# Reworking the final combine: token-major y rows in DRAM, eight blocks shared out between diagonal matmuls and a scale-and-add path, and a new finishing order

A Trainium2 kernel in raw Bass, reviewed for correctness before it was run.

## The reference

~~~python
import numpy as np
import jax
import jax.numpy as jnp
def _softmax(x, axis=-1):
    return jax.nn.softmax(x, axis=axis)
def _gelu(x):
    return jax.nn.gelu(x, approximate=True)
def _silu(x):
    return jax.nn.silu(x)
def _sigmoid(x):
    return jax.nn.sigmoid(x)
def _layernorm(x, axis=-1, eps=1e-05):
    m = jnp.mean(x, axis=axis, keepdims=True)
    v = jnp.var(x, axis=axis, keepdims=True)
    return (x - m) / jnp.sqrt(v + eps)
def _scatter_add(tgt, idx, src, axis=0):
    return tgt.at[idx].add(src)
def _segment_sum(src, seg, n):
    return jax.ops.segment_sum(src, seg, n)
kernel_name = 'mk_adaln_d1_jaxref_r8_8e65b1'
def setup_inputs(seed: int=0):
    np.random.seed(seed)
    _w = jnp.asarray
    def _L0_attn_setup():
        import jax, jax.numpy as jnp
        import numpy as np
        B, N, D, H = (4, 512, 128, 16)
        HD = D // H
        EPS_NORM = 1e-12
        EPS_LN = 1e-05
        def _silu(x):
            return x * jax.nn.sigmoid(x)
        def _simple_gla(q, k, v, f):
            qT = jnp.moveaxis(q, 1, 0)
            kT = jnp.moveaxis(k, 1, 0)
            vT = jnp.moveaxis(v, 1, 0)
            fT = jnp.moveaxis(f, 1, 0)
            def step(S, inp):
                qt, kt, vt, ft = inp
                S = jnp.exp(ft)[..., None, None] * S + kt[..., :, None] * vt[..., None, :]
                o = jnp.einsum('bhk,bhkv->bhv', qt, S)
                return (S, o)
            S0 = jnp.zeros((q.shape[0], q.shape[2], q.shape[3], v.shape[3]), q.dtype)
            _, o = jax.lax.scan(step, S0, (qT, kT, vT, fT))
            return jnp.moveaxis(o, 0, 1)
        key = jax.random.key(seed)
        ks = jax.random.split(key, 9)
        s = 0.02
        return {'x': jax.random.normal(ks[0], (B, N, D), jnp.float32), 'Wq': jax.random.normal(ks[1], (D, D), jnp.float32) * s, 'Wk': jax.random.normal(ks[2], (D, D), jnp.float32) * s, 'Wv': jax.random.normal(ks[3], (D, D), jnp.float32) * s, 'Wf': jax.random.normal(ks[4], (H, D), jnp.float32) * s, 'Wg1': jax.random.normal(ks[5], (HD, D), jnp.float32) * s, 'Wg2': jax.random.normal(ks[6], (D, HD), jnp.float32) * s, 'ln_w': jnp.ones((D,), jnp.float32), 'Wo': jax.random.normal(ks[7], (D, D), jnp.float32) * s}
    _L0_attn_in = _L0_attn_setup()
    def _L0_ffn_setup():
        import jax, jax.numpy as jnp
        import numpy as np
        B, S, DIM = (2, 256, 128)
        HID = 256
        E, NSH, TOPK = (8, 2, 2)
        def _ffn(x, w1, w2, w3):
            return jax.nn.silu(x @ w1.T) * (x @ w3.T) @ w2.T
        key = jax.random.key(seed)
        ks = jax.random.split(key, 8)
        sc = 0.02
        return {'x': jax.random.normal(ks[0], (B, S, DIM), jnp.float32), 'router_w': jax.random.normal(ks[1], (E, DIM), jnp.float32) * sc, 'expert_bias': jnp.zeros((E,), jnp.float32), 'w1': jax.random.normal(ks[2], (E, HID, DIM), jnp.float32) * sc, 'w3': jax.random.normal(ks[3], (E, HID, DIM), jnp.float32) * sc, 'w2': jax.random.normal(ks[4], (E, DIM, HID), jnp.float32) * sc, 'sw1': jax.random.normal(ks[5], (NSH, HID, DIM), jnp.float32) * sc, 'sw3': jax.random.normal(ks[6], (NSH, HID, DIM), jnp.float32) * sc, 'sw2': jax.random.normal(ks[7], (NSH, DIM, HID), jnp.float32) * sc}
    _L0_ffn_in = _L0_ffn_setup()
    _L0_c = _w((lambda *s: np.random.randn(*s).astype(np.float32) * 0.05)(4, 128))
    _L0_wmod = _w((lambda *s: np.random.randn(*s).astype(np.float32) * 0.05)(128, 6 * 128) * 128 ** (-0.5))
    _d = {'L0_attn_x': _L0_attn_in['x'], 'L0_attn_Wq': _L0_attn_in['Wq'], 'L0_attn_Wk': _L0_attn_in['Wk'], 'L0_attn_Wv': _L0_attn_in['Wv'], 'L0_attn_Wf': _L0_attn_in['Wf'], 'L0_attn_Wg1': _L0_attn_in['Wg1'], 'L0_attn_Wg2': _L0_attn_in['Wg2'], 'L0_attn_ln_w': _L0_attn_in['ln_w'], 'L0_attn_Wo': _L0_attn_in['Wo'], 'L0_ffn_router_w': _L0_ffn_in['router_w'], 'L0_ffn_expert_bias': _L0_ffn_in['expert_bias'], 'L0_ffn_w1': _L0_ffn_in['w1'], 'L0_ffn_w3': _L0_ffn_in['w3'], 'L0_ffn_w2': _L0_ffn_in['w2'], 'L0_ffn_sw1': _L0_ffn_in['sw1'], 'L0_ffn_sw3': _L0_ffn_in['sw3'], 'L0_ffn_sw2': _L0_ffn_in['sw2'], 'L0_c': _L0_c, 'L0_wmod': _L0_wmod}
    _x0 = _d['L0_attn_x']
    _d['L0_attn_x'] = jax.random.normal(jax.random.fold_in(jax.random.key(seed), 1), (4, 1024, 128), dtype=_x0.dtype)
    del _x0
    return _d
def reference(L0_attn_x, L0_attn_Wq, L0_attn_Wk, L0_attn_Wv, L0_attn_Wf, L0_attn_Wg1, L0_attn_Wg2, L0_attn_ln_w, L0_attn_Wo, L0_ffn_router_w, L0_ffn_expert_bias, L0_ffn_w1, L0_ffn_w3, L0_ffn_w2, L0_ffn_sw1, L0_ffn_sw3, L0_ffn_sw2, L0_c, L0_wmod):
    def _L0_attn_ref(x, Wq, Wk, Wv, Wf, Wg1, Wg2, ln_w, Wo):
        import jax, jax.numpy as jnp
        import numpy as np
        B, N, D, H = (4, 512, 128, 16)
        HD = D // H
        EPS_NORM = 1e-12
        EPS_LN = 1e-05
        def _silu(x):
            return x * jax.nn.sigmoid(x)
        def _simple_gla(q, k, v, f):
            qT = jnp.moveaxis(q, 1, 0)
            kT = jnp.moveaxis(k, 1, 0)
            vT = jnp.moveaxis(v, 1, 0)
            fT = jnp.moveaxis(f, 1, 0)
            def step(S, inp):
                qt, kt, vt, ft = inp
                S = jnp.exp(ft)[..., None, None] * S + kt[..., :, None] * vt[..., None, :]
                o = jnp.einsum('bhk,bhkv->bhv', qt, S)
                return (S, o)
            S0 = jnp.zeros((q.shape[0], q.shape[2], q.shape[3], v.shape[3]), q.dtype)
            _, o = jax.lax.scan(step, S0, (qT, kT, vT, fT))
            return jnp.moveaxis(o, 0, 1)
        b, n, d = x.shape
        q = _silu(x @ Wq.T).reshape(b, n, H, HD)
        k = _silu(x @ Wk.T).reshape(b, n, H, HD)
        v = _silu(x @ Wv.T).reshape(b, n, H, HD)
        f = jax.nn.log_sigmoid(x @ Wf.T)
        k = k / jnp.maximum(jnp.linalg.norm(k, axis=-1, keepdims=True), EPS_NORM)
        o = _simple_gla(q, k, v, f).reshape(b, n, d)
        gate = jax.nn.sigmoid(x @ Wg1.T @ Wg2.T)
        o = o * gate
        mu = jnp.mean(o, axis=-1, keepdims=True)
        xc = o - mu
        var = jnp.mean(xc * xc, axis=-1, keepdims=True)
        o = xc / jnp.sqrt(var + EPS_LN) * ln_w
        return o @ Wo.T
    def _L0_ffn_ref(x, router_w, expert_bias, w1, w3, w2, sw1, sw3, sw2):
        import jax, jax.numpy as jnp
        import numpy as np
        B, S, DIM = (2, 256, 128)
        HID = 256
        E, NSH, TOPK = (8, 2, 2)
        def _ffn(x, w1, w2, w3):
            return jax.nn.silu(x @ w1.T) * (x @ w3.T) @ w2.T
        bs, sl, d = x.shape
        xf = x.reshape(-1, d)
        shared = jnp.zeros_like(xf)
        for i in range(sw1.shape[0]):
            shared = shared + _ffn(xf, sw1[i], sw2[i], sw3[i])
        logits = xf @ router_w.T + expert_bias
        rw, sel = jax.lax.top_k(logits, TOPK)
        rw = jax.nn.softmax(rw.astype(jnp.float32), axis=-1).astype(x.dtype)
        onehot = jax.nn.one_hot(sel, E, dtype=x.dtype)
        combine = jnp.einsum('tk,tke->te', rw, onehot)
        def body(acc, ew):
            e1, e3, e2, cw = ew
            acc = acc + cw[:, None] * _ffn(xf, e1, e2, e3)
            return (acc, None)
        out, _ = jax.lax.scan(body, jnp.zeros_like(xf), (w1, w3, w2, combine.T))
        out = out + shared
        return out.reshape(bs, sl, -1)
    x = L0_attn_x
    mod = (_silu(L0_c) @ L0_wmod).reshape(L0_c.shape[0], 6, 1, -1)
    sa, ca, ga, sb, cb, gb = (mod[:, 0], mod[:, 1], mod[:, 2], mod[:, 3], mod[:, 4], mod[:, 5])
    ga = (2 * (ga >= 0) - 1) * jnp.maximum(jnp.abs(ga), 0.25)
    gb = (2 * (gb >= 0) - 1) * jnp.maximum(jnp.abs(gb), 0.25)
    h = _layernorm(x, axis=-1) * (1 + ca) + sa
    x = x + ga * _L0_attn_ref(h, L0_attn_Wq, L0_attn_Wk, L0_attn_Wv, L0_attn_Wf, L0_attn_Wg1, L0_attn_Wg2, L0_attn_ln_w, L0_attn_Wo)
    h = _layernorm(x, axis=-1) * (1 + cb) + sb
    x = x + gb * _L0_ffn_ref(h, L0_ffn_router_w, L0_ffn_expert_bias, L0_ffn_w1, L0_ffn_w3, L0_ffn_w2, L0_ffn_sw1, L0_ffn_sw3, L0_ffn_sw2)
    return x
_drawn_inputs = setup_inputs
def setup_inputs(seed=0):
    import zlib
    import numpy as np
    out = dict(_drawn_inputs(seed))
    spreads = {'L0_attn_ln_w': (1.0, 0.6), 'L0_ffn_expert_bias': (0.0, 0.8)}
    factors = {'L0_attn_Wf': 8.0,
     'L0_attn_Wg1': 8.0,
     'L0_attn_Wg2': 8.0,
     'L0_ffn_router_w': 8.0,
     'L0_ffn_w1': 8.0,
     'L0_ffn_w3': 8.0,
     'L0_ffn_w2': 8.0,
     'L0_ffn_sw1': 8.0,
     'L0_ffn_sw3': 8.0,
     'L0_ffn_sw2': 8.0}
    for name, (base, spread) in spreads.items():
        noise = np.random.default_rng([zlib.crc32(name.encode()), seed]).standard_normal(out[name].shape)
        drawn = base * np.exp(spread * noise) if base else spread * noise
        out[name] = jnp.asarray(drawn.astype(out[name].dtype))
    for name, factor in factors.items():
        out[name] = (out[name] * factor).astype(out[name].dtype)
    return out
~~~

## The kernel before

This version passed the check below.

Parts that the change does not touch are left out, as marked.

~~~python
from contextlib import ExitStack
import concourse.bass as bass
from concourse import mybir
ALU = mybir.AluOpType
ACT = mybir.ActivationFunctionType
AX = mybir.AxisListType
F32 = mybir.dt.float32
F32R = mybir.dt.float32r
I32 = mybir.dt.int32
U32 = mybir.dt.uint32
P = 128
TB = 512
NT = TB // P
RSQRT_SEED = 0x5F3759DF
def wait(eng, sem, value):
    if isinstance(value, int) and value <= 0:
        return
    eng.wait_ge(sem, value)
class Chain:
    def __init__(self, eng, sem, before):
        self.eng, self.sem, self.before, self.n = eng, sem, before, 0
    def __call__(self, ins):
        self.n += 1
        ins.then_inc(self.sem, 1)
        self.eng.wait_ge(self.sem, self.before + self.n)
def rsqrt(dve, link, y, x, t, s):
    link(dve.tensor_scalar(t.bitcast(I32), x.bitcast(I32), 1, None, ALU.logical_shift_right))
    link(dve.tensor_scalar(y.bitcast(I32), t.bitcast(I32), -1, RSQRT_SEED, ALU.mult, ALU.add))
    link(dve.tensor_tensor(t, x, y, ALU.mult))
    link(dve.scalar_tensor_tensor(t, t, -0.5, y, ALU.mult, ALU.mult))
    link(dve.scalar_tensor_tensor(y, t, 1.5, y, ALU.add, ALU.mult))
    root = 0.375 ** 0.5
    link(dve.scalar_tensor_tensor(t, x, root, y, ALU.mult, ALU.mult))
    link(dve.tensor_tensor(s, t, y, ALU.mult))
    link(dve.scalar_tensor_tensor(t, s, -1.25 / root, s, ALU.add, ALU.mult))
    link(dve.scalar_tensor_tensor(y, t, 1.875, y, ALU.add, ALU.mult))
RSQRT_STEPS = 9
U = 12
RING = 4
AHEAD, BEHIND = 2, 2
LOAD = 2
DIAG_LATE, KEEP = 4, 7
def build(nc, x, cmod, attw, wg12, w13T, w2T, bias, consts, ids, tiles, pads, H, out):
    B, N, D = x.shape
    HD = D // H
    NEXP = bias.shape[0]
    NFF = w13T.shape[1]
    NSH = NFF - NEXP
    HID = w13T.shape[2] // 2
    NB = B * N // TB
    BPB = N // TB
    NC = HID // P
    NF1 = NSH * NC
    NTOK = B * N
    REG = NTOK + P
    NTILE = tiles.shape[1] - NEXP
    TURNS = NTILE // U
    ROW = P + 1
    NQ = 2 * H
    assert NQ * HD // 2 == P
    assert D == P and NC == 2 and NEXP == 8 and NSH == 2 and HD == 8 and N % TB == 0
    assert NTILE % U == 0 and U % RING == 0 and NTILE >= 2 * NTOK // P + NEXP - 1 and TURNS >= 3
    h_dram = nc.dram_tensor("h_dram", [NEXP * REG + (NTILE - 2 * NTOK // P) * P, ROW], F32).ap()
    y_dram = nc.dram_tensor("y_dram", [2 * NTOK + pads.shape[0] * P, P], F32).ap()
    y_tiles = y_dram[0:2 * NTOK].rearrange("(n p) d -> p n d", p=P)
    x_tiles = x.rearrange("b (k t p) d -> (b k) p t d", t=NT, p=P)
    out_tiles = out.rearrange("b (k t p) d -> p (b k t) d", t=NT, p=P)
    with ExitStack() as ctx:
        def sb(name, shape, dt=F32):
            return ctx.enter_context(nc.sbuf_tensor(name, shape, dt))
        def sem(name):
            return ctx.enter_context(nc.semaphore(name))
        def parts(whole, *widths):
            ends = [sum(widths[:n + 1]) for n in range(len(widths))]
            return [whole[:, e - w:e] for e, w in zip(ends, widths)]
        consts_sb = sb("consts_sb", list(consts.shape))
        ident, head_ones, center, before, ones, mean_col, expert_no, keep, region = \
            parts(consts_sb, P, H, P, P, P, 1, NEXP, NB, NEXP)
        ids_sb = sb("ids_sb", [P, 2, NB * NT], I32)
        tiles_sb = sb("tiles_sb", [1, NTILE + NEXP])
        tile_no, one_row = tiles_sb[:, 0:NTILE], tiles_sb[:, NTILE:NTILE + NEXP]
        spread_v = sb("spread_v", [P, HD, P], F32R)
        gather_v = sb("gather_v", [P, 2, NQ])
# ... lines 84 to 124 left out
        NSQ = NT * H + 2 * NT
# ... lines 126 to 130 left out
        S = sb("S", [P, HD, TB])
# ... lines 132 to 154 left out
        G = G.rearrange("p (c n) -> p c n", n=TB)
# ... lines 156 to 182 left out
        ff = [ctx.enter_context(nc.psum_tensor(f"ff{n}", [P, TB], F32)) for n in range(4)]
        ybank = ctx.enter_context(nc.psum_tensor("ybank", [P, TB], F32))
        at = [ctx.enter_context(nc.psum_tensor(f"at{n}", [P, TB], F32)) for n in range(2)]
        obank = ctx.enter_context(nc.psum_tensor("obank", [P, TB], F32))
# ... lines 187 to 247 left out
        s_tanh = sem("s_tanh")
        s_wt = sem("s_wt")
        s_early = sem("s_early")
        s_pos = sem("s_pos")
# ... lines 252 to 260 left out
        s_shared = sem("s_shared")
        s_xsh = sem("s_xsh")
        s_wog = sem("s_wog")
        s_woc = sem("s_woc")
# ... lines 265 to 267 left out
        s_scan = [sem(f"s_scan{n}") for n in range(2)]
        s_tab = sem("s_tab")
        s_prow = sem("s_prow")
        s_table = sem("s_table")
        s_pad = sem("s_pad")
        s_trow = [sem(f"s_trow{u}") for u in range(U)]
        s_yrow = [sem(f"s_yrow{u}") for u in range(U)]
        s_tr = sem("s_tr")
        s_th = sem("s_th")
        s_staged = sem("s_staged")
        s_tf1 = sem("s_tf1")
        s_tsilu = sem("s_tsilu")
        s_tG = sem("s_tG")
        s_tf2 = sem("s_tf2")
        s_ty = sem("s_ty")
        s_yin = [sem(f"s_yin{b}") for b in range(NB)]
        s_diag = sem("s_diag")
        s_diag_late = sem("s_diag_late")
        s_sum = sem("s_sum")
        s_fin = sem("s_fin")
        s_out3 = sem("s_out3")
        s_store = sem("s_store")
        TGT_STEPS = 3
        RT_STEPS = 5
        block = ctx.enter_context(nc.Block())
        def on(f, b, *a):
            if 0 <= b < NB:
                f(b, *a)
        def half(v):
            return v % 2
        def scans(b, v):
            return HD // 2 * b + v // 2 + 1
        def squares(b):
            return (x_sq_end, t_sq_end, mu_end) if b == NB - 1 else (x_sq, t_sq, mu)
        def token_rows(b):
            return h2_spare if b == NB - 2 else h2
        def hidden(b, n):
            return (G[:, n, :] if b < NB - 1 else (qT, decay)[n // NC][:, n % NC, :])
        def pair_of(b, n):
            return (abank, bbank) if b > NB - 3 and n % 2 == 0 else (ff[0], ff[1])
        def down_bank(b):
            return obank if b == NB - 2 else ff[0]
        def wait_scatter(eng, b):
            if b >= 0:
                eng.wait_ge(s_scatter[b % 2], 16 * 2 * NT * (b // 2 + 1))
        def projected(b, n):
            return abank if b else (abank, bbank, at[1], obank, bbank)[n]
        ORDER = (1, 3, 2, 4, 0)
        def turns(eng, body):
            for q in range(TURNS):
                body(q, q == 0, q == TURNS - 1)
        def step(f, q, u, off, first, last):
            turn, slot = divmod(u + off, U)
            if not (first and turn < 0) and not (last and turn > 0):
                f(q + turn if turn else q, slot)
        def expert_numbers(j, engine):
            return nc.values_load_multi_w_load_instructions(
                tile_expert[0:1, bass.ds(j, LOAD * U)], engines=(engine,), min_val=0, max_val=NEXP - 1,
                skip_runtime_bounds_check_because="the table holds minima with NEXP - 1")[1]
        @block.sync
        def _(sp):
            sp.dma_start(xall[:, 0:NT, :], x_tiles[0]).then_inc(ld["x0"], 16)
            sp.dma_start(cmod_sb[:, :], cmod).then_inc(ld["mod"], 16)
            sp.dma_start(wg_sb[:, :], wg12).then_inc(ld["attw"], 16)
            sp.dma_start(attw_sb[:, :], attw).then_inc(ld["attw"], 16)
            sp.dma_start(consts_sb[:, :], consts).then_inc(ld["consts"], 16)
            sp.dma_start(xall[:, NT:2 * NT, :], x_tiles[1]).then_inc(ld["x1"], 16)
            for b in range(2, NB):
                sp.dma_start(xall[:, b * NT:(b + 1) * NT, :], x_tiles[b]).then_inc(ld["xrest"], 16)
            sp.dma_start(bias_sb[:, :], bias.partition_broadcast(P)).then_inc(ld["table"], 16)
            sp.dma_start(ids_sb[:, :, :], ids).then_inc(ld["table"], 16)
            sp.dma_start(tiles_sb[:, :], tiles).then_inc(ld["table"], 16)
            sp.dma_start(w13, w13T[:, 0:NSH, :]).then_inc(ld["w13"], 16)
            sp.dma_start(w2_sb[:, :, :, :], w2T).then_inc(ld["w2"], 16)
            sp.dma_start(w13_all[:, :, :], w13T[:, NSH:, :]).then_inc(ld["w13_all"], 16)
            sp.dma_start(h_dram[NEXP * REG:, :].rearrange("(n p) w -> n p w", p=P),
                         pads[NEXP:, :, :]).then_inc(s_pad, 16)
            sp.wait_ge(s_prow, 1)
            pad_rows = nc.values_load_multi_w_load_instructions(
                pad_row[0:1, :], engines=(mybir.EngineType.SP,), min_val=0, max_val=(NEXP - 1) * REG + NTOK,
                skip_runtime_bounds_check_because="a region holds NTOK rows and a tile more")[1]
            for e in range(NEXP):
                sp.dma_start(h_dram[bass.ds(pad_rows[e], P), :], pads[e, :, :]).then_inc(s_pad, 16)
            sp.wait_ge(s_table, 1)
            sp.wait_ge(s_pad, 16 * (NEXP + 1))
            wait_scatter(sp, NB - 2)
            wait_scatter(sp, NB - 1)
            def body(q, first, last):
                for u in range(U):
                    r = sp.value_load(tile_row[0:1, bass.ds(q * U + u, 1)], min_val=0, max_val=h_dram.shape[0] - P)
                    wait(sp, s_yrow[u], 16 * q)
                    sp.dma_start(rows[:, u, :], h_dram[bass.ds(r, P), :]).then_inc(s_trow[u], 16)
            turns(sp, body)
            for u in range(U):
                sp.wait_ge(s_yrow[u], 16 * TURNS)
            for b in range(NB):
                for k in range(2):
                    sp.dma_start(y_in[k][:, b, :].rearrange("p (t n) -> p t n", n=P),
                                 y_tiles[:, (k * NB + b) * NT:(k * NB + b + 1) * NT, :]).then_inc(s_yin[b], 16)
            for b in range(NB):
                sp.wait_ge(s_out3, b + 1)
                sp.dma_start(out_tiles[:, b * NT:(b + 1) * NT, :], xall[:, b * NT:(b + 1) * NT, :]).then_inc(s_store, 16)
            sp.wait_ge(s_store, 16 * NB)
        LD = {"consts": 16, "mod": 16, "attw": 2 * 16, "x0": 16, "x1": 16, "xrest": (NB - 2) * 16, "w13": 16, "w13_all": 16, "w2": 16, "table": 3 * 16}
        @block.tensor
        def _(pe):
            def split3(dst, w_hi, w_lo, h_hi, h_lo):
                pe.matmul(dst, w_hi, h_hi, start=True, stop=False)
                pe.matmul(dst, w_hi, h_lo, start=False, stop=False)
                return pe.matmul(dst, w_lo, h_hi, start=False, stop=True)
            pe.wait_ge(ld["mod"], LD["mod"])
            pe.wait_ge(s_sc, 1)
            for n, j in enumerate((0, 1, 3, 4)):
                ins = pe.matmul(ff[0][:, n * B:(n + 1) * B], wmod_sb[:, j * P:(j + 1) * P], sc[:, :], start=True, stop=True)
            ins.then_inc(s_mod, 1)
            pe.wait_ge(ld["attw"], LD["attw"])
            pe.matmul(bbank[:, 0:P], wg1_sb[:, :], wg2_sb[:, :], start=True, stop=True).then_inc(s_mod, 1)
            def by_row(bank, j):
                pe.wait_ge(s_scw, 1)
# ... lines 387 to 397 left out
            def project(b, n):
# ... lines 399 to 401 left out
                elif b:
                    wait(pe, s_act, 5 * b + n)
                elif n == len(ORDER) - 1:
                    pe.wait_ge(s_act, 2)
                w = ORDER[n]
# ... lines 407 to 416 left out
            def transpose_rn(b):
                wait(pe, s_rnw, b + 1)
                wait(pe, s_act, 5 * b + 5 if b else 1)
                for t in range(NT):
                    ins = pe.transpose(abank[:, t * P:(t + 1) * P],
# ... lines 422 to 430 left out
            def gather(b, k):
                if k == 0:
                    wait(pe, s_og, b)
                    wait(pe, s_qS, (HD - 1) * b + HD // 2)
                    if b == 0:
                        pe.wait_ge(s_gather, 2)
                else:
                    wait(pe, s_qS, (HD - 1) * (b + 1))
                    wait(pe, s_q7, b + 1)
# ... lines 440 to 664 left out
                for c in range(NC):
                    ins = pe.matmul(bank[:, 0:P], t_G[:, u % RING, c * P:(c + 1) * P],
                                    w_2[:, bass.ds(e * HID + c * P, P)], start=(c == 0), stop=(c == NC - 1))
                ins.then_inc(s_tf2, 1)
            def body(q, start, end):
                for u in range(U):
                    first(q, u)
                    step(rows_T, q, u, AHEAD, start, end)
                    step(second, q, u, -BEHIND, start, end)
                if end:
                    for n in range(BEHIND):
                        second(q, U - BEHIND + n)
            for u in range(AHEAD):
                rows_T(0, u)
            turns(pe, body)
            for _ in range(KEEP):
                pe.matmul(at[0][:, :], ident[:, :], xall[:, 0:NT, :].rearrange("p t n -> p (t n)"), start=True, stop=True)
            for b in range(NB):
                if b < DIAG_LATE:
                    pe.wait_ge(s_diag, b + 1)
                else:
                    pe.wait_ge(s_diag_late, b - DIAG_LATE + 1)
                pe.wait_ge(s_yin[b], 32)
                wait(pe, s_fin, b - len(sum_banks) + 1)
                for t in range(NT):
                    for k in range(2):
                        ins = pe.matmul(sum_banks[b % len(sum_banks)][:, t * P:(t + 1) * P], diag[b][:, k, t, :],
                                        y_in[k][:, b, t * P:(t + 1) * P], start=(k == 0), stop=(k == 1))
                ins.then_inc(s_sum, 1)
        @block.scalar
        def _(act):
            act.wait_ge(ld["mod"], LD["mod"])
            act.activation(sc[:, :], c_sb[:, :], ACT.Silu).then_inc(s_sc, 1)
            def normalise_x1(b):
                wait(act, s_st1, min(b, 3) + 1)
                wait(act, s_t1, b)
                for t in range(NT):
                    col = b * NT + t
                    ins = act.activation(xn1[:, t, :], xall[:, col, :], ACT.Identity, bias=nmr1[:, col:col + 1],
                                         scale=rstd1[:, col:col + 1])
                ins.then_inc(s_xn1, 1)
            def modulate_1(b):
                wait(act, s_t1, b + 1)
                wait(act, s_hT_lo, b)
                act.activation(hT[:, :], abank[:, :], ACT.Identity, bias=shift1[:, b:b + 1], scale=scale1[:, b:b + 1]) \
                    .then_inc(s_hT, 1)
                wait(act, s_hT, b + 1)
                wait(act, s_proj, 5 * b)
                act.activation(hT_hi[:, :], hT[:, :], ACT.Copy).then_inc(s_hT_hi, 1)
            def activate(b, n, dst, func, scale=1.0):
                wait(act, s_proj, 5 * b + n + 1)
                act.activation(dst, projected(b, n)[:, :], func, scale=scale).then_inc(s_act, 1)
            def take_k(b):
                wait(act, s_khat, b)
# ... lines 719 to 725 left out
            def finish_decay(b):
                wait(act, s_act, 5 * b + 2)
                act.activation(decay[:, b % 2, :], decay[:, b % 2, :], ACT.Copy, bias=0.5, scale=0.5).then_inc(s_decay, 1)
            def take_v(b):
                wait(act, s_v_lo, b)
                activate(b, 2, vT[:, :], ACT.Silu)
            def split_v(b):
                wait(act, s_vb, HD * b)
                wait(act, s_act, 5 * b + 3)
                act.activation(vT_hi[:, :], vT[:, :], ACT.Copy).then_inc(s_v_hi, 1)
            def take_gate(b):
                wait(act, s_og, b - 1)
# ... lines 738 to 750 left out
            def widen_norms(b):
                wait(act, s_rs, RSQRT_STEPS * (b + 1))
                wait(act, s_rnT, b)
                act.activation(rn_wide[:, :, :, :], rn.rearrange("p (t h) -> p t h", h=H).unsqueeze(3)
                               .broadcast_to([P, NT, H, HD]), ACT.Copy).then_inc(s_rnw, 1)
            def normalise_x2(b):
                wait(act, s_st2, b + 1)
                wait(act, s_t2, b)
                for t in range(NT):
                    ins = act.activation(xn2[:, t, :], xall[:, b * NT + t, :], ACT.Identity, bias=nmr2[:, t:t + 1],
                                         scale=rstd2[:, t:t + 1])
                ins.then_inc(s_xn2, 1)
            def modulate_2(b):
# ... lines 764 to 770 left out
            def split_h2(b):
                wait(act, s_f1, NF1 * b)
                wait(act, s_h2T, b + 1)
                act.activation(h2T_hi[:, :], h2T[:, :], ACT.Copy).then_inc(s_h2_hi, 1)
            def take_rows(b):
                bank = at[0] if b == NB - 1 else abank if b == NB - 2 else bbank
# ... lines 777 to 791 left out
            def weigh(b):
                wait(act, s_dif, b + 1)
                wait(act, s_wt, b)
                act.activation(tanh_d[:, :], dif[:, :], ACT.Tanh, scale=0.5).then_inc(s_tanh, 1)
            def take_shared(b):
                wait(act, s_f2, b + 1)
                wait(act, s_xsh, b)
                act.activation(shared[:, :, :], down_bank(b)[:, :].rearrange("p (t n) -> p t n", n=P), ACT.Copy).then_inc(s_shared, 1)
            def split_w13():
                for e in range(NSH):
                    act.activation(w13_hi[:, e, :], w13[:, e, :], ACT.Copy).then_inc(s_w13_hi, 1)
            normalise_x1(0)
            act.wait_ge(s_watt, 1)
            act.activation(watt_hi[:, :, :], watt[:, :, :], ACT.Copy).then_inc(s_watt_hi, 1)
            act.wait_ge(s_ready, 1)
            modulate_1(0)
# ... lines 808 to 815 left out
            def first_period():
# ... lines 817 to 827 left out
                act.wait_ge(s_woc, 1)
                act.activation(wo_c[:, :, :], bbank[:, :].rearrange("p (b n) -> p b n", n=P), ACT.Copy).then_inc(s_woc, 1)
            def period(i):
                on(modulate_1, i + 1)
# ... lines 832 to 888 left out
            def take_rows_T(q, u):
                j = q * U + u
                wait(act, s_tr, j + 1)
                wait(act, s_tf1, j - RING + 1)
                act.activation(t_h[:, u % RING, :], at[u % 2][:, 0:P], ACT.Copy).then_inc(s_th, 1)
            def silu_rows(q, u):
                j = q * U + u
                wait(act, s_tf1, j + 1)
                wait(act, s_tG, j - 1)
                act.activation(t_silu[:, u % 2, :], ff[u % RING][:, 0:HID], ACT.Silu).then_inc(s_tsilu, 1)
            def take_y(q, u):
                j = q * U + u
                wait(act, s_tf2, j + 1)
                wait(act, s_yrow[u], 16 * q)
                act.activation(y_sb[:, u, :], (ybank, obank)[u % 2][:, 0:P], ACT.Copy).then_inc(s_ty, 1)
            def body(q, start, end):
                for u in range(U):
                    silu_rows(q, u)
                    step(take_rows_T, q, u, AHEAD, start, end)
                    step(take_y, q, u, -BEHIND, start, end)
                if end:
                    for n in range(BEHIND):
                        take_y(q, U - BEHIND + n)
            for u in range(AHEAD):
                take_rows_T(0, u)
            turns(act, body)
            act.wait_ge(s_wt, NB)
            for b in range(DIAG_LATE, NB):
                for k in range(2):
                    for t in range(NT):
                        ins = act.activation(diag[b][:, k, t, :], ident[:, :], ACT.Copy,
                                             scale=wt[:, k, b * NT + t:b * NT + t + 1])
                ins.then_inc(s_diag_late, 1)
        @block.gpsimd
        def _(pool):
            def split_h(b):
                wait(pool, s_hT_hi, b + 1)
                wait(pool, s_proj, 5 * b)
                pool.tensor_tensor(hT_lo[:, :], hT[:, :], hT_hi[:, :].bitcast(F32), ALU.subtract).then_inc(s_hT_lo, 1)
            def split_v(b):
                wait(pool, s_vb, HD * b)
                wait(pool, s_v_hi, b + 1)
                pool.tensor_tensor(vT_lo[:, :], vT[:, :], vT_hi[:, :].bitcast(F32), ALU.subtract).then_inc(s_v_lo, 1)
            def split_h2(b):
                wait(pool, s_f1, NF1 * b)
                wait(pool, s_h2_hi, b + 1)
                pool.tensor_tensor(h2T_lo[:, :], h2T[:, :], h2T_hi[:, :].bitcast(F32), ALU.subtract).then_inc(s_h2_lo, 1)
            def query(b, v):
                wait(pool, s_scan[half(v)], scans(b, v))
                wait(pool, s_red, 2 * (b - 1) + 1 + v // (HD // 2))
                if v == 0:
                    wait(pool, s_act, 5 * b + 5)
                pool.tensor_tensor(qS[:, v, :], S[:, v, :], qT[:, b % 2, :], ALU.mult).then_inc(s_qS, 1)
            def add_shared(b):
                wait(pool, s_shared, b + 1)
                x_b = xall[:, b * NT:(b + 1) * NT, :]
                pool.tensor_tensor(x_b, x_b, shared[:, :, :], ALU.add).then_inc(s_xsh, 1)
            def number_rows(b):
                wait(pool, s_hrow, b + 1)
                own = ids_sb[:, :, b * NT:(b + 1) * NT]
                pool.tensor_copy(token_rows(b)[:, :, :, P].bitcast(I32), own).then_inc(s_ids, 1)
            def scatter(b, first, last):
# ... lines 951 to 955 left out
                for n in range(first, last):
                    k, t = divmod(n, NT)
                    pool.indirect_dma_start(
                        out=h_dram[:, :], out_offset=bass.IndirectOffsetOnAxis(ap=target_i[:, b % 2, k, t:t + 1], axis=0),
                        in_=token_rows(b)[:, k, t, :], in_offset=None).then_inc(s_scatter[b % 2], 16)
            def score_gap(b):
                wait(pool, s_rt, RT_STEPS * b + 2)
                wait(pool, s_tanh, b)
                pool.tensor_tensor(dif[:, :], top[:, :, 0], top[:, :, 1], ALU.subtract).then_inc(s_dif, 1)
            def weights(b):
                wait(pool, s_tanh, b + 1)
                for k, sign in enumerate((0.5, -0.5)):
                    ins = pool.tensor_scalar(wt[:, k, b * NT:(b + 1) * NT], tanh_d[:, :], sign, 0.5, ALU.mult, ALU.add)
                ins.then_inc(s_wt, 1)
            def split_w13():
                for e in range(NSH):
# ... lines 972 to 1041 left out
                weights(c)
                number_rows(c)
                scatter(c, 0, 8)
                add_shared(b)
                add_shared(c)
            first_period()
            for i in range(1, NB):
                period(i)
            drain()
            def body(q, start, end):
                for u in range(U):
                    j = q * U + u
                    wait(pool, s_ty, j + 1)
                    wait(pool, s_trow[u], 16 * q + 16)
                    pool.indirect_dma_start(
                        out=y_dram[:, :], out_offset=bass.IndirectOffsetOnAxis(ap=rows[:, u, P:P + 1].bitcast(I32), axis=0),
                        in_=y_sb[:, u, :], in_offset=None).then_inc(s_yrow[u], 16)
            turns(pool, body)
        @block.vector
        def _(dve):
            link = Chain(dve, s_set, 0)
            def raw_statistics(a, b):
                for t in range(a, b):
                    ins = dve.bn_stats(bn[:, t, :], xall[:, t, :])
                link(ins)
            def statistics_1(a, b, bank=None):
                var, spare = (var1[:, a:b], tmp1[:, a:b]) if bank is None else (bank[:, 0:b - a], bank[:, b - a:2 * (b - a)])
                for t in range(a, b):
                    ins = dve.bn_aggr(mv[:, t, :], bn[:, t, :])
                link(ins)
                link(dve.tensor_scalar(var, mv[:, a:b, 1], 1e-5, None, ALU.add))
                rsqrt(dve, link, rstd1[:, a:b], var, spare, tmp1[:, a:b])
                dve.scalar_tensor_tensor(nmr1[:, a:b], mv[:, a:b, 0], -1.0, rstd1[:, a:b], ALU.mult, ALU.mult) \
                    .then_inc(s_st1, 1)
            dve.memset(x_sq[:, NT * H:], 1.0)
            dve.wait_ge(ld["x0"], LD["x0"])
            raw_statistics(0, NT)
# ... lines 1079 to 1081 left out
            for n, dst, one in ((0, shift1, 0.0), (1, scale1, 1.0), (2, shift2, 0.0), (3, scale2, 1.0)):
                ins = dve.tensor_scalar(dst[:, :].rearrange("p (b k) -> p b k", k=BPB),
                                        m[:, n * B:(n + 1) * B].unsqueeze(2).broadcast_to([P, B, BPB]), one, None, ALU.add)
            ins.then_inc(s_ready, 1)
            dve.wait_ge(ld["attw"], LD["attw"])
# ... lines 1087 to 1105 left out
            def gains(n, bank, dst, sign, size):
# ... lines 1107 to 1110 left out
                link(dve.tensor_tensor(size, size, g, ALU.max))
                link(dve.scalar_tensor_tensor(dst[:, :, :], sign, -1.0, size, ALU.add, ALU.mult))
                dve.nop().then_inc(s_gains, 1)
            def fold_gain_a():
                link(dve.tensor_scalar(wo_ln[:, :], wo_sb[:, :], lnw_sb[:, 0:1], None, ALU.mult))
                link(dve.tensor_tensor(xn2[:, :, :], gain_a[:, :, :], wo_ln[:, :].unsqueeze(1).broadcast_to([P, B, P]), ALU.mult))
                dve.nop().then_inc(s_wog, 1)
# ... lines 1118 to 1121 left out
            def count_tiles(link):
                link(dve.tensor_tensor(counts[:, :], base[0:1, :], region[0:1, :], ALU.subtract))
                link(dve.tensor_scalar(ntiles_i[:, :], counts[:, :], float(P - 1), None, ALU.add))
                link(dve.tensor_scalar(ntiles_i[:, :], ntiles_i[:, :], P.bit_length() - 1, None, ALU.logical_shift_right))
                link(dve.tensor_copy(ntiles[:, :], ntiles_i[:, :]))
                link(dve.tensor_tensor_scan(last[:, :], one_row, ntiles[:, :], 0.0, ALU.mult, ALU.add))
                link(dve.tensor_scalar(jump[:, :], ntiles[:, :], float(-P), float(REG), ALU.mult, ALU.add))
            def tiles_past(link):
                link(dve.tensor_tensor(past[:, :, :], tile_no.unsqueeze(2).broadcast_to(table),
# ... lines 1131 to 1164 left out
            def gate_o(b):
# ... lines 1166 to 1168 left out
                wait(dve, s_sq, b)
                dve.scalar_tensor_tensor(og[:, :], gate[:, b % 2, :], 1.0, obank[:, :], ALU.add, ALU.mult).then_inc(s_og, 1)
            def clamp_norms(b):
                wait(dve, s_n2, b + 1)
                wait(dve, s_musq, b - 1)
                dve.tensor_scalar(x_sq[:, 0:NT * H], x_sq[:, 0:NT * H], 1e-24, None, ALU.max).then_inc(s_n2c, 1)
            def o_variance(b):
                wait(dve, s_var, b + 1)
                wait(dve, s_musq, b + 1)
                ovar = squares(b)[0][:, NT * H:NT * H + NT]
                dve.scalar_tensor_tensor(ovar, ovar, 4e-5, mean_sq[:, :], ALU.add, ALU.subtract).then_inc(s_varc, 1)
            def roots(n, a, z, norms, ovars, vars2):
                wait(dve, s_n2c, norms)
# ... lines 1182 to 1216 left out
            def variance_2(b):
                wait(dve, s_st, 2 * b + 2)
                dve.tensor_scalar(squares(b)[0][:, NT * H + NT:], mv2[:, :, 1], 1e-5, None, ALU.add).then_inc(s_var2, 1)
            def offset_2(b):
                wait(dve, s_xn2, b)
# ... lines 1222 to 1245 left out
            def targets(b):
# ... lines 1247 to 1249 left out
                link(dve.tensor_tensor(place, place, base[:, :].unsqueeze(1).broadcast_to(wide), ALU.add))
                dve.tensor_tensor(base[:, :], base[:, :], pos[:, NT * NEXP:], ALU.add).then_inc(s_base, 1)
                link(dve.tensor_tensor(chosen[:, :, :, :], hot[:, :, :, :], place.unsqueeze(1).broadcast_to(pair), ALU.mult))
                wait_scatter(dve, b - 2)
# ... lines 1254 to 1385 left out
                j = q * U + u
                wait(dve, s_tsilu, j + 1)
                wait(dve, s_tf2, j - RING + 1)
                dve.tensor_tensor(t_G[:, u % RING, :], ff[u % RING][:, HID:2 * HID], t_silu[:, u % 2, :], ALU.mult) \
                    .then_inc(s_tG, 1)
            def body(q, start, end):
                for u in range(U):
                    step(bring, q, u, AHEAD, start, end)
                    gated(q, u)
            for u in range(AHEAD):
                bring(0, u)
            turns(dve, body)
            def diagonals(b):
                for k in range(2):
                    ins = dve.tensor_tensor(diag[b][:, k, :, :], ident[:, :].unsqueeze(1).broadcast_to([P, NT, P]),
                                            wt[:, k, b * NT:(b + 1) * NT].unsqueeze(2).broadcast_to([P, NT, P]), ALU.mult)
                ins.then_inc(s_diag, 1)
            def gain_sum(b):
                dve.wait_ge(s_sum, b + 1)
                dve.tensor_tensor(total[:, b, :].rearrange("p (t n) -> p t n", n=P),
                                  sum_banks[b % len(sum_banks)][:, :].rearrange("p (t n) -> p t n", n=P),
                                  gain_b[:, b // BPB, :].unsqueeze(1).broadcast_to([P, NT, P]), ALU.mult).then_inc(s_fin, 1)
            def add_x(b):
                dve.wait_ge(s_fin, b + 1)
                x_b = xall[:, b * NT:(b + 1) * NT, :]
                dve.tensor_tensor(x_b, total[:, b, :].rearrange("p (t n) -> p t n", n=P), x_b, ALU.add).then_inc(s_out3, 1)
            dve.wait_ge(s_wt, NB)
            dve.wait_ge(s_xsh, NB)
            for b in range(DIAG_LATE):
                diagonals(b)
            for b in range(NB):
                gain_sum(b)
                if b >= 1:
                    add_x(b - 1)
            add_x(NB - 1)
def gathered_order(H, HD):
    return [h * HD + half * (HD // 2) + n for n in range(HD // 2) for half in range(2) for h in range(H)]
def constants(H, HD, NEXP, NB, BPB):
    import numpy as np
    p = np.arange(P)
    parts = [
        np.eye(P),
        p[:, None] // HD == np.arange(H)[None, :],
        np.eye(P) - 1.0 / P,
        p[:, None] < p[None, :],
        np.ones((P, P)),
        np.full((P, 1), 1.0 / P),
        np.broadcast_to(np.arange(NEXP), (P, NEXP)),
        np.broadcast_to(np.arange(NB) % BPB != 0, (P, NB)),
        np.broadcast_to(np.arange(NEXP) * (NB * TB + P), (P, NEXP)),
    ]
    return np.concatenate([np.asarray(a, np.float32) for a in parts], axis=1)
def tables(NTOK, NEXP):
    import numpy as np
    tile = np.arange(NTOK // P)
    ids = np.arange(P)[:, None, None] + tile[None, None, :] * P + np.array([0, NTOK])[None, :, None]
    full = 2 * NTOK // P
    ntile = -(-(full + NEXP - 1) // U) * U
    pads = np.zeros((NEXP + ntile - full, P, P + 1), np.float32)
    pads[:, :, P] = (2 * NTOK + np.arange(pads.shape[0] * P, dtype=np.int32)).reshape(-1, P).view(np.float32)
    row = np.concatenate([np.arange(ntile), np.ones(NEXP)]).astype(np.float32).reshape(1, -1)
    return ids.astype(np.int32), row, pads
def kernel(L0_attn_x, L0_attn_Wq, L0_attn_Wk, L0_attn_Wv, L0_attn_Wf, L0_attn_Wg1, L0_attn_Wg2, L0_attn_ln_w,
           L0_attn_Wo, L0_ffn_router_w, L0_ffn_expert_bias, L0_ffn_w1, L0_ffn_w3, L0_ffn_w2, L0_ffn_sw1, L0_ffn_sw3,
           L0_ffn_sw2, L0_c, L0_wmod):
    import numpy as np
    import concourse.bacc as bacc
    from concourse.bass_utils import run_bass_kernel_spmd
    x = np.asarray(L0_attn_x)
    B, N, D = x.shape
    H = L0_attn_Wf.shape[0]
    NEXP, HID = L0_ffn_w1.shape[:2]
    NC = HID // P
    order = gathered_order(H, D // H)
    w1 = np.concatenate([np.asarray(L0_ffn_sw1), np.asarray(L0_ffn_w1)])
    w3 = np.concatenate([np.asarray(L0_ffn_sw3), np.asarray(L0_ffn_w3)])
    w2 = np.concatenate([np.asarray(L0_ffn_sw2), np.asarray(L0_ffn_w2)])
    NFF = w1.shape[0]
    w13 = np.stack([w1, w3], axis=1)
    ids, tiles, pads = tables(B * N, NEXP)
    arrays = {
        "x": x,
        "cmod": np.concatenate([np.asarray(L0_c).T, np.asarray(L0_wmod)], axis=1),
        "attw": np.concatenate([np.asarray(w).T for w in (L0_attn_Wq, L0_attn_Wk, L0_attn_Wv, L0_attn_Wf)]
                               + [np.asarray(L0_attn_Wo).T[order], np.asarray(L0_attn_ln_w).reshape(D, 1)[order], np.asarray(L0_ffn_router_w).T], axis=1),
        "wg12": np.concatenate([np.asarray(L0_attn_Wg1), np.asarray(L0_attn_Wg2).T[:, order]], axis=1),
        "w13T": w13.transpose(3, 0, 1, 2).reshape(D, NFF, 2 * HID),
        "w2T": w2.reshape(NFF, D, NC, P).transpose(3, 0, 2, 1),
        "bias": np.asarray(L0_ffn_expert_bias),
        "consts": constants(H, D // H, NEXP, B * N // TB, N // TB),
        "ids": ids,
        "tiles": tiles,
        "pads": pads,
# ... lines 1479 to 1481 left out
    for name, a in arrays.items():
        a = np.ascontiguousarray(a)
        in_map[f"in_{name}"] = a
        args.append(nc.dram_tensor(f"in_{name}", a.shape, mybir.dt.from_np(a.dtype), kind="ExternalInput").ap())
    args.append(H)
    args.append(nc.dram_tensor("out_0", x.shape, mybir.dt.from_np(x.dtype), kind="ExternalOutput").ap())
# ... lines 1488 to 1491 left out
~~~

## The change

The tail combines two expert outputs per token with their routing weights, multiplies by the gain and adds to x. Instead of forming diagonal weight matrices for all eight blocks, the change keeps the PE path for six blocks (three sets of diagonals assigned to VectorE, three to ScalarE). Blocks 2 and 5 are scaled in place by ScalarE and summed by GpSimd, which takes load off the tail's busiest engines. Scattered rows are renumbered so that each partition's four rows of a block lie contiguously in DRAM, which gives longer runs for the final loads, and blocks finish in the order `FIN`.

~~~diff
--- before.py
+++ after.py
@@ -38,9 +38,9 @@
 U = 12
 RING = 4
 AHEAD, BEHIND = 2, 2
 LOAD = 2
-DIAG_LATE, KEEP = 4, 7
+BY_DVE, BY_ACT, SCALED, KEEP = (0, 1, 3), (4, 6, 7), (2, 5), 7
 def build(nc, x, cmod, attw, wg12, w13T, w2T, bias, consts, ids, tiles, pads, H, out):
     B, N, D = x.shape
     HD = D // H
     NEXP = bias.shape[0]
@@ -61,9 +61,9 @@
     assert D == P and NC == 2 and NEXP == 8 and NSH == 2 and HD == 8 and N % TB == 0
     assert NTILE % U == 0 and U % RING == 0 and NTILE >= 2 * NTOK // P + NEXP - 1 and TURNS >= 3
     h_dram = nc.dram_tensor("h_dram", [NEXP * REG + (NTILE - 2 * NTOK // P) * P, ROW], F32).ap()
     y_dram = nc.dram_tensor("y_dram", [2 * NTOK + pads.shape[0] * P, P], F32).ap()
-    y_tiles = y_dram[0:2 * NTOK].rearrange("(n p) d -> p n d", p=P)
+    y_tiles = y_dram[0:2 * NTOK].rearrange("(b k p t) d -> b k p t d", k=2, p=P, t=NT)
     x_tiles = x.rearrange("b (k t p) d -> (b k) p t d", t=NT, p=P)
     out_tiles = out.rearrange("b (k t p) d -> p (b k t) d", t=NT, p=P)
     with ExitStack() as ctx:
         def sb(name, shape, dt=F32):
@@ -282,14 +282,18 @@
         s_ty = sem("s_ty")
         s_yin = [sem(f"s_yin{b}") for b in range(NB)]
         s_diag = sem("s_diag")
         s_diag_late = sem("s_diag_late")
+        s_scaled = sem("s_scaled")
+        s_added = sem("s_added")
         s_sum = sem("s_sum")
         s_fin = sem("s_fin")
         s_out3 = sem("s_out3")
         s_store = sem("s_store")
         TGT_STEPS = 3
         RT_STEPS = 5
+        SUMMED = [b for b in range(NB) if b not in SCALED]
+        FIN = (0, 1, 3, 4, 2, 6, 7, 5)
         block = ctx.enter_context(nc.Block())
         def on(f, b, *a):
             if 0 <= b < NB:
                 f(b, *a)
@@ -362,11 +366,11 @@
                 sp.wait_ge(s_yrow[u], 16 * TURNS)
             for b in range(NB):
                 for k in range(2):
                     sp.dma_start(y_in[k][:, b, :].rearrange("p (t n) -> p t n", n=P),
-                                 y_tiles[:, (k * NB + b) * NT:(k * NB + b + 1) * NT, :]).then_inc(s_yin[b], 16)
-            for b in range(NB):
-                sp.wait_ge(s_out3, b + 1)
+                                 y_tiles[b, k]).then_inc(s_yin[b], 16)
+            for n, b in enumerate(FIN):
+                sp.wait_ge(s_out3, n + 1)
                 sp.dma_start(out_tiles[:, b * NT:(b + 1) * NT, :], xall[:, b * NT:(b + 1) * NT, :]).then_inc(s_store, 16)
             sp.wait_ge(s_store, 16 * NB)
         LD = {"consts": 16, "mod": 16, "attw": 2 * 16, "x0": 16, "x1": 16, "xrest": (NB - 2) * 16, "w13": 16, "w13_all": 16, "w2": 16, "table": 3 * 16}
         @block.tensor
@@ -679,14 +683,16 @@
             turns(pe, body)
             for _ in range(KEEP):
                 pe.matmul(at[0][:, :], ident[:, :], xall[:, 0:NT, :].rearrange("p t n -> p (t n)"), start=True, stop=True)
             for b in range(NB):
-                if b < DIAG_LATE:
-                    pe.wait_ge(s_diag, b + 1)
+                if b in SCALED:
+                    continue
+                if b in BY_DVE:
+                    pe.wait_ge(s_diag, BY_DVE.index(b) + 1)
                 else:
-                    pe.wait_ge(s_diag_late, b - DIAG_LATE + 1)
+                    pe.wait_ge(s_diag_late, BY_ACT.index(b) + 1)
                 pe.wait_ge(s_yin[b], 32)
-                wait(pe, s_fin, b - len(sum_banks) + 1)
+                wait(pe, s_fin, FIN.index(b - len(sum_banks)) + 1 if b >= len(sum_banks) else 0)
                 for t in range(NT):
                     for k in range(2):
                         ins = pe.matmul(sum_banks[b % len(sum_banks)][:, t * P:(t + 1) * P], diag[b][:, k, t, :],
                                         y_in[k][:, b, t * P:(t + 1) * P], start=(k == 0), stop=(k == 1))
@@ -912,14 +918,22 @@
             for u in range(AHEAD):
                 take_rows_T(0, u)
             turns(act, body)
             act.wait_ge(s_wt, NB)
-            for b in range(DIAG_LATE, NB):
+            for b in BY_ACT:
                 for k in range(2):
                     for t in range(NT):
                         ins = act.activation(diag[b][:, k, t, :], ident[:, :], ACT.Copy,
                                              scale=wt[:, k, b * NT + t:b * NT + t + 1])
                 ins.then_inc(s_diag_late, 1)
+            for b in SCALED:
+                act.wait_ge(s_yin[b], 32)
+                for k in range(2):
+                    for t in range(NT):
+                        c = slice(t * P, (t + 1) * P)
+                        ins = act.activation(y_in[k][:, b, c], y_in[k][:, b, c], ACT.Copy,
+                                             scale=wt[:, k, b * NT + t:b * NT + t + 1])
+                ins.then_inc(s_scaled, 1)
         @block.gpsimd
         def _(pool):
             def split_h(b):
                 wait(pool, s_hT_hi, b + 1)
@@ -1056,8 +1070,11 @@
                     pool.indirect_dma_start(
                         out=y_dram[:, :], out_offset=bass.IndirectOffsetOnAxis(ap=rows[:, u, P:P + 1].bitcast(I32), axis=0),
                         in_=y_sb[:, u, :], in_offset=None).then_inc(s_yrow[u], 16)
             turns(pool, body)
+            for n, b in enumerate(SCALED):
+                pool.wait_ge(s_scaled, n + 1)
+                pool.tensor_tensor(total[:, b, :], y_in[0][:, b, :], y_in[1][:, b, :], ALU.add).then_inc(s_added, 1)
         @block.vector
         def _(dve):
             link = Chain(dve, s_set, 0)
             def raw_statistics(a, b):
@@ -1400,25 +1417,26 @@
                     ins = dve.tensor_tensor(diag[b][:, k, :, :], ident[:, :].unsqueeze(1).broadcast_to([P, NT, P]),
                                             wt[:, k, b * NT:(b + 1) * NT].unsqueeze(2).broadcast_to([P, NT, P]), ALU.mult)
                 ins.then_inc(s_diag, 1)
             def gain_sum(b):
-                dve.wait_ge(s_sum, b + 1)
+                if b in SCALED:
+                    dve.wait_ge(s_added, SCALED.index(b) + 1)
+                    both_sums = total[:, b, :]
+                else:
+                    dve.wait_ge(s_sum, SUMMED.index(b) + 1)
+                    both_sums = sum_banks[b % len(sum_banks)][:, :]
                 dve.tensor_tensor(total[:, b, :].rearrange("p (t n) -> p t n", n=P),
-                                  sum_banks[b % len(sum_banks)][:, :].rearrange("p (t n) -> p t n", n=P),
+                                  both_sums.rearrange("p (t n) -> p t n", n=P),
                                   gain_b[:, b // BPB, :].unsqueeze(1).broadcast_to([P, NT, P]), ALU.mult).then_inc(s_fin, 1)
             def add_x(b):
-                dve.wait_ge(s_fin, b + 1)
+                dve.wait_ge(s_fin, FIN.index(b) + 1)
                 x_b = xall[:, b * NT:(b + 1) * NT, :]
                 dve.tensor_tensor(x_b, total[:, b, :].rearrange("p (t n) -> p t n", n=P), x_b, ALU.add).then_inc(s_out3, 1)
-            dve.wait_ge(s_wt, NB)
-            dve.wait_ge(s_xsh, NB)
-            for b in range(DIAG_LATE):
-                diagonals(b)
-            for b in range(NB):
+            for n, b in enumerate(FIN):
                 gain_sum(b)
-                if b >= 1:
-                    add_x(b - 1)
-            add_x(NB - 1)
+                if n >= 1:
+                    add_x(FIN[n - 1])
+            add_x(FIN[NB - 1])
 def gathered_order(H, HD):
     return [h * HD + half * (HD // 2) + n for n in range(HD // 2) for half in range(2) for h in range(H)]
 def constants(H, HD, NEXP, NB, BPB):
     import numpy as np
@@ -1437,9 +1455,10 @@
     return np.concatenate([np.asarray(a, np.float32) for a in parts], axis=1)
 def tables(NTOK, NEXP):
     import numpy as np
     tile = np.arange(NTOK // P)
-    ids = np.arange(P)[:, None, None] + tile[None, None, :] * P + np.array([0, NTOK])[None, :, None]
+    block, t = divmod(tile, NT)
+    ids = np.arange(P)[:, None, None] * NT + (block * 2 * TB + t)[None, None, :] + np.array([0, TB])[None, :, None]
     full = 2 * NTOK // P
     ntile = -(-(full + NEXP - 1) // U) * U
     pads = np.zeros((NEXP + ntile - full, P, P + 1), np.float32)
     pads[:, :, P] = (2 * NTOK + np.arange(pads.shape[0] * P, dtype=np.int32)).reshape(-1, P).view(np.float32)
~~~

## The check

The check is the build for the chip, then a run in the instruction-level simulator with its race detector on. The run must end, and the outputs must be finite and agree with the reference within bounds. The ways it can end:

A. it passes
B. a data race: two accesses to the same memory (SBUF, PSUM or DRAM) that nothing orders, a PSUM bank conflict among them
C. a semaphore race: a wait that different increments can meet, or an increment or clear that is not ordered with a wait and can change what the wait sees
D. deadlock or hang: instructions wait on each other for ever, whether the build finds the cycle, the simulator stops, or the run times out
E. NaN or inf turns up in an output or on the way
F. wrong values: finite, but they differ from the reference by more than the check allows
G. a read of memory that was never written or still holds another tile's data, or an access out of bounds
H. the build refuses the kernel: no space, an operand or instruction that the hardware rules do not allow, or a check of the builder such as low-precision accumulation
I. the chip stops the program with an error

## The review, before the run

**Diagonals and `s_diag` (least trusted).** PE now does `pe.wait_ge(s_diag, BY_DVE.index(b) + 1)` for blocks 0, 1 and 3, so it needs `s_diag` to reach 1, 2 and 3. The only visible increment is `ins.then_inc(s_diag, 1)` inside `diagonals(b)` on VectorE.

The old tail called it with `for b in range(DIAG_LATE): diagonals(b)`. The diff removes that loop along with `dve.wait_ge(s_wt, NB)` and `dve.wait_ge(s_xsh, NB)`. The new tail goes straight to `for n, b in enumerate(FIN): gain_sum(b)`. No `for b in BY_DVE: diagonals(b)` replaces it.

An omitted line could not make the call. `diagonals` is a local function defined after `turns(dve, body)`, so nothing run earlier in that function can call it. Hunk offsets are consistent (+17 before and at this hunk, +18 after), so no insertion is hidden. In the old version four calls matched waits 1 to 4 exactly, which leaves no room for another producer.

The end state follows:
- PE finishes its turns and the `KEEP` matmuls, reaches b = 0 and waits for `s_diag >= 1` with the value at 0.
- VectorE starts with `FIN[0] = 0`. `gain_sum(0)` waits for `s_sum >= 1`, which PE never gives.
- SP waits for `s_out3 >= 1`, which needs `add_x(0)`.
- ScalarE and GpSimd finish their own sections, since their waits there do not depend on these.

PE, VectorE and SP wait for ever.

**Could something fail earlier?**
- ScalarE in-place scaling: `act.wait_ge(s_yin[b], 32)` covers both loads of the block, and `act.wait_ge(s_wt, NB)` covers `wt`. PE skips blocks 2 and 5, so it does not read those `y_in` slices. Safe.
- GpSimd add: `pool.wait_ge(s_scaled, n + 1)` orders it after all eight ACTIVATEs of that block. The chain `s_yin` ← SP ← all `s_yrow` puts the `total` write after the whole expert loop. The allocation of `total` is not shown, but the old code wrote it at an equivalent point, so an alias race is unlikely.
- VectorE's dropped `s_xsh` wait: `add_x` writes `xall`, which `add_shared` writes too. It is not reached anyway.

**Other counts, had PE proceeded.** `SUMMED` is 0, 1, 3, 4, 6, 7, and `s_sum` waits run 1 to 6, matching PE's order. `s_added` gives 1 and 2 for blocks 2 and 5. `add_x` uses `FIN.index(b) + 1`, matching VectorE's order of `s_fin`. The SP stores follow `FIN` with `n + 1`. The bank-reuse wait converts to a `FIN` position. If there are four banks, block 6 waits for 5, which VectorE reaches using blocks 0, 1, 3, 4 and the scaled block 2. No cycle there.

**Layout.** `ids` is p·4 + block·1024 + t + {0, 512}. `y_tiles` splits rows as `(b k p t)` with strides 1024, 512, 4, 1. These agree, and the maximum is 8191, below `2 * NTOK` = 8192, so pad rows stay apart. `y_tiles[b, k]` is [128, 4, 128], matching the destination. Shape [P, 2, 32] still fits `ids_sb`.

**Operands and numerics.** GpSimd touches only SBUF tensors here, as it must, since it has no PSUM access. The scaled path is ordinary fp32 arithmetic. Two new semaphores should not exceed the 256 on the core, of which some are reserved.

**Verdict.** The layout and scaled path hold up, but blocks 0, 1 and 3 have a consumer for their diagonals and no producer. The unwritten diagonals are never read, because the wait stops PE first. So the symptom is a hang rather than an uninitialised read or wrong values.

A 2%, B 2%, C 1%, D 92%, E 0%, F 1%, G 1%, H 1%, I 0%

Forecast: D.

## The result

The version deadlocked.

~~~text
DeadlockException: Deadlock detected!
simulate(): machine quiescent with 17 timeline(s) still parked — deadlock:
  core 0 I-1230: parked on SemWait { wait: SyncWait { sync_type: semaphore, id: 240, ant_name: Some("s_out3"), wait_mode: sem_ge_imm, wait_value: Some(1), wait_reg: None }, receive_overhead_ns: 0 }
  core 0 I-4834: parked on SemWait { wait: SyncWait { sync_type: semaphore, id: 234, ant_name: Some("s_diag"), wait_mode: sem_ge_imm, wait_value: Some(1), wait_reg: None }, receive_overhead_ns: 12 }
  core 0 I-9755: parked on SemWait { wait: SyncWait { sync_type: semaphore, id: 238, ant_name: Some("s_sum"), wait_mode: sem_ge_imm, wait_value: Some(1), wait_reg: None }, receive_overhead_ns: 7 }
  core 0 I-9757: parked on DeviceAcquire { device: Engine { engine: DVE, component: WAIT_STAGE }, role: OTHER, parts: DeviceParts { mask: 65535, mode: 0 } }
  core 0 I-9759: parked on DeviceAcquire { device: Engine { engine: DVE, component: WAIT_STAGE }, role: OTHER, parts: DeviceParts { mask: 65535, mode: 0 } }
  core 0 I-9761: parked on DeviceAcquire { device: Engine { engine: DVE, component: WAIT_STAGE }, role: OTHER, parts: DeviceParts { mask: 65535, mode: 0 } }
  core 0 I-9763: parked on DeviceAcquire { device: Engine { engine: DVE, component: WAIT_STAGE }, role: OTHER, parts: DeviceParts { mask: 65535, mode: 0 } }
  core 0 I-9765: parked on DeviceAcquire { device: Engine { engine: DVE, component: WAIT_STAGE }, role: OTHER, parts: DeviceParts { mask: 65535, mode: 0 } }
  core 0 I-9767: parked on DeviceAcquire { device: Engine { engine: DVE, component: WAIT_STAGE }, role: OTHER, parts: DeviceParts { mask: 65535, mode: 0 } }
  core 0 I-9769: parked on DeviceAcquire { device: Engine { engine: DVE, component: WAIT_STAGE }, role: OTHER, parts: DeviceParts { mask: 65535, mode: 0 } }
  core 0 I-9771: parked on DeviceAcquire { device: Engine { engine: DVE, component: WAIT_STAGE }, role: OTHER, parts: DeviceParts { mask: 65535, mode: 0 } }
  core 0 I-9779: parked on DeviceAcquire { device: Engine { engine: DVE, component: ISSUE_QUEUE }, role: OTHER, parts: DeviceParts { mask: 65535, mode: 0 } }
  core 0 I-9792: parked on SemWait { wait: SyncWait { sync_type: semaphore, id: 97, ant_name: Some("barrier_Pool_Activation_PE_DVE_SP_release"), wait_mode: sem_ge_imm, wait_value: Some(1), wait_reg: None }, receive_overhead_ns: 4 }
  core 0 I-9800: parked on SemWait { wait: SyncWait { sync_type: semaphore, id: 96, ant_name: Some("barrier_Pool_Activation_PE_DVE_SP_gather"), wait_mode: sem_ge_imm, wait_valu
~~~

## The repair

A later version passed the same check. Against the failing version:

~~~diff
--- before.py
+++ after.py
@@ -685,22 +685,25 @@
                 pe.matmul(at[0][:, :], ident[:, :], xall[:, 0:NT, :].rearrange("p t n -> p (t n)"), start=True, stop=True)
             for b in range(NB):
                 if b in SCALED:
                     continue
                 if b in BY_DVE:
                     pe.wait_ge(s_diag, BY_DVE.index(b) + 1)
                 else:
                     pe.wait_ge(s_diag_late, BY_ACT.index(b) + 1)
                 pe.wait_ge(s_yin[b], 32)
-                wait(pe, s_fin, FIN.index(b - len(sum_banks)) + 1 if b >= len(sum_banks) else 0)
+                n = SUMMED.index(b)
+                bank = sum_banks[n % len(sum_banks)]
+                if n >= len(sum_banks):
+                    pe.wait_ge(s_fin, FIN.index(SUMMED[n - len(sum_banks)]) + 1)
                 for t in range(NT):
                     for k in range(2):
-                        ins = pe.matmul(sum_banks[b % len(sum_banks)][:, t * P:(t + 1) * P], diag[b][:, k, t, :],
+                        ins = pe.matmul(bank[:, t * P:(t + 1) * P], diag[b][:, k, t, :],
                                         y_in[k][:, b, t * P:(t + 1) * P], start=(k == 0), stop=(k == 1))
                 ins.then_inc(s_sum, 1)
         @block.scalar
         def _(act):
             act.wait_ge(ld["mod"], LD["mod"])
             act.activation(sc[:, :], c_sb[:, :], ACT.Silu).then_inc(s_sc, 1)
             def normalise_x1(b):
                 wait(act, s_st1, min(b, 3) + 1)
                 wait(act, s_t1, b)
@@ -1417,26 +1420,30 @@
                     ins = dve.tensor_tensor(diag[b][:, k, :, :], ident[:, :].unsqueeze(1).broadcast_to([P, NT, P]),
                                             wt[:, k, b * NT:(b + 1) * NT].unsqueeze(2).broadcast_to([P, NT, P]), ALU.mult)
                 ins.then_inc(s_diag, 1)
             def gain_sum(b):
                 if b in SCALED:
                     dve.wait_ge(s_added, SCALED.index(b) + 1)
                     both_sums = total[:, b, :]
                 else:
                     dve.wait_ge(s_sum, SUMMED.index(b) + 1)
-                    both_sums = sum_banks[b % len(sum_banks)][:, :]
+                    both_sums = sum_banks[SUMMED.index(b) % len(sum_banks)][:, :]
                 dve.tensor_tensor(total[:, b, :].rearrange("p (t n) -> p t n", n=P),
                                   both_sums.rearrange("p (t n) -> p t n", n=P),
                                   gain_b[:, b // BPB, :].unsqueeze(1).broadcast_to([P, NT, P]), ALU.mult).then_inc(s_fin, 1)
             def add_x(b):
                 dve.wait_ge(s_fin, FIN.index(b) + 1)
                 x_b = xall[:, b * NT:(b + 1) * NT, :]
                 dve.tensor_tensor(x_b, total[:, b, :].rearrange("p (t n) -> p t n", n=P), x_b, ALU.add).then_inc(s_out3, 1)
+            dve.wait_ge(s_wt, NB)
+            dve.wait_ge(s_xsh, NB)
+            for b in BY_DVE:
+                diagonals(b)
             for n, b in enumerate(FIN):
                 gain_sum(b)
                 if n >= 1:
                     add_x(FIN[n - 1])
             add_x(FIN[NB - 1])
 def gathered_order(H, HD):
     return [h * HD + half * (HD // 2) + n for n in range(HD // 2) for half in range(2) for h in range(H)]
 def constants(H, HD, NEXP, NB, BPB):
     import numpy as np
~~~

## Which parts matter

Each of these was run through the same check:

- only the part of the repair at lines 694 to 697 (from `wait(pe, s_fin, FIN.index(b - len(sum_banks)) + 1 if b >= len(sum_bank`) of the failing version: deadlocked, as before
- only the part of the repair at lines 1426 to 1426 (from `both_sums = sum_banks[b % len(sum_banks)][:, :]`) of the failing version: deadlocked, as before
- only the part of the repair at lines 1434 to 1434 (from `for n, b in enumerate(FIN):`) of the failing version: passed the check

## Why

**The fault.** The change removes VectorE's only calls of `diagonals`. The old tail read:

- `dve.wait_ge(s_wt, NB)`
- `dve.wait_ge(s_xsh, NB)`
- `for b in range(DIAG_LATE):` with `diagonals(b)`

All of these are deleted, and the tail goes from the definition of `add_x` straight to `for n, b in enumerate(FIN):` and `gain_sum(b)`. The function `diagonals` stays, with the only visible `ins.then_inc(s_diag, 1)`, but nothing calls it. PE keeps its side: `pe.wait_ge(s_diag, BY_DVE.index(b) + 1)`, that is 1, 2 and 3 for blocks 0, 1 and 3. The semaphore gets no increments where the version before gave four for four waits.

**Order of events.** In code order:

1. PE ends its expert turns, runs the `KEEP` matmuls and reaches b = 0. It waits for `s_diag` >= 1. No engine holds this increment back; the program does not contain it.
2. VectorE ends its turns and enters `gain_sum(0)`, since `FIN[0]` is 0. It waits for `s_sum` >= `SUMMED.index(0) + 1` = 1. PE's increment of `s_sum` stands after PE's wait in step 1.
3. SP issues its `y_in` loads, then waits for `s_out3` >= 1. That increment is in `add_x(0)`, which VectorE reaches only after `gain_sum(0)` and `gain_sum(1)`.

The first three parked entries of the message name exactly `s_out3`, `s_diag` and `s_sum`, each with `wait_value: Some(1)`. The entries parked on `DeviceAcquire` are on the DVE's `WAIT_STAGE` and `ISSUE_QUEUE`, which fits work queued behind its wait. The `barrier_...` entries fit engines that wait for the others at a common barrier. The message does not name those engines.

This is a starved chain rather than a closed cycle: every wait leads back to PE's, and PE's has no producer.

**The repair.** The part at line 1434 alone passed the check. It puts back the waits on `s_wt` and `s_xsh` and adds `for b in BY_DVE:` with `diagonals(b)`. The three calls raise `s_diag` to 1, 2 and 3, just what PE waits for. It cures the fault: the diagonals that the matmuls read are now written, and no wait was weakened.

The other two parts renumber the PSUM banks by position in `SUMMED`, on PE and in `gain_sum`, and wait on the matching `s_fin` count. Each alone deadlocked as before, and the version with the old numbering passed once the calls were back. They have nothing to do with the fault.

**Not settled.** The three statements of the deciding part were run only together. The calls are what `s_diag` needs. `dve.wait_ge(s_wt, NB)` orders VectorE's read of `wt` after GpSimd's `weights`, and `s_xsh` orders `xall` after `add_shared`. Whether the calls alone would pass, or would be reported as a race, was not run. The gain from the bank renumbering, if any, is not shown either.

## On a chip

Yes: PE would wait on `s_diag` for an increment that no instruction makes, and VectorE and SP would wait behind it until the execute times out. This rests on the code and on the Trainium skill's "Debugging Trainium Hangs", which lists unsatisfiable semaphore waits among the causes of kernel-level hangs and gives `NRT_TIMEOUT` or status 1204 as the outcome; no run on a chip is shown.

## The review in hindsight

The forecast was right in letter and cause. The deciding step was to ask of `pe.wait_ge(s_diag, BY_DVE.index(b) + 1)` who makes the increment, and to find that the only one sits in `diagonals`, whose call went out with the old loop. The review then closed the obvious escape. It noted that the function is defined after `turns(dve, body)`, so no earlier line could call it, and that the hunk offsets leave no room for a hidden insertion. The three parked waits came out as it listed them.

One side check was thinner than it looks. The bank-reuse wait was cleared only under "If there are four banks". With two banks the same line would have made a real cycle. PE's block 4 would wait for `FIN.index(2) + 1` = 5 on `s_fin`, while VectorE's `gain_sum(2)` follows `gain_sum(4)`, which needs PE's block 4. The length of `sum_banks` is not printed, so the review could not settle it. The run that passed with the old bank numbering shows that this case does not arise here.

## What to carry to other kernels

When a change divides a loop's work among engines, list every semaphore and count its increments per call site, not per definition: a function that holds the only `then_inc` does nothing if its call was deleted. Compare the removed lines of a rewritten tail with the added ones and account for each removed call and wait. A wait whose producer is gone can park several engines, so trace the parked waits back to the one that nothing in the program can satisfy.
